# A change to a kernel

A Trainium2 kernel in raw Bass. Each change is traced through the code before it is run; then its result is given, and at the end why.

## The inputs

From the reference program:

~~~python
kernel_name = 'mk_vit_tower_d1_tok_img4096_r4_6351e1'
~~~

The reference program's inputs, by name, type and shape:

~~~text
x: float32 [32, 128, 64, 2]
L0_tok_log_dt: float32 [128]
L0_tok_B: float32 [128, 64, 2]
L0_tok_inv_A_real: float32 [128, 64]
L0_tok_A_imag: float32 [128, 64]
L0_attn_weight: float32 [1024, 1024]
L0_attn_bias: float32 [1024]
L0_ffn_W: float32 [1024, 1024]
L0_ffn_b: float32 [1024]
L0_ffn_A: float32 [4, 8, 1024]
L0_ffn_Bm: float32 [4, 1024, 8]
L0_ffn_Wr: float32 [4, 1024]
~~~

## The kernel

This version passes the check below. Parts that the changes do not touch are left out, as marked.

~~~python
from contextlib import ExitStack
from math import factorial, log, pi
import concourse.bass as bass
from concourse import mybir
F32 = mybir.dt.float32
F32R = mybir.dt.float32r
F16 = mybir.dt.float16
BF16 = mybir.dt.bfloat16
U32 = mybir.dt.uint32
ALU = mybir.AluOpType
ACT = mybir.ActivationFunctionType
AX = mybir.AxisListType
P = 128
C, H, N = 32, 128, 64
L = 1024
E, R = 4, 8
ER = E * R
G = ER + E
KB = L // P
HT = 8
TT = HT * C
TILES = H // HT
SUB = TT // P
HS = P // C
KL = 3 * ER + 2
HALF = L // 2
# ... lines 27 to 36 left out
LN2_HI = 0.693359375
LN2_LO = LN2 - LN2_HI
EXPS = 14
# ... lines 40 to 46 stand in the diff
PRE = EXPS + 40
def at_least(engine, semaphore, value):
    if isinstance(value, int) and value <= 0:
        return
    engine.wait_ge(semaphore, value)
def program(nc, x, log_dt, B, inv_A_real, A_imag, attn_w, attn_b, ffn_w, ffn_b, lora_a, lora_b,
            gate_w, out):
    with ExitStack() as ctx:
        def sb(name, shape, dt=F32):
            return ctx.enter_context(nc.sbuf_tensor(name, shape, dt))
        def sem(name):
            return ctx.enter_context(nc.semaphore(name))
# ... lines 59 to 63 left out
        lb = sb("lb", [KL, L], F32R)
        ident = sb("ident", [P, P])
        steps_b = sb("steps_b", [P, P])
        steps_a = sb("steps_a", [P, NA])
        half_pi = sb("half_pi", [P, 1])
        quarter = sb("quarter", [P, 1])
        eps = sb("eps", [P, 1])
        ones = sb("ones", [P, 2])
        q1 = sb("q1", [P, KB, H])
        q2 = sb("q2", [P, KB, H])
        z_re = sb("z_re", [P, H])
# ... lines 75 to 81 stand in the diff
        unscale = sb("unscale", [P, 2])
        x_raw = sb("x_raw", [P, SUB, 2, 2 * N])
        x_t = sb("x_t", [P, 2, TT])
        phase = sb("phase", [P, HT, P])
        decay = sb("decay", [P, HT, P])
        turn_u = sb("turn_u", [P, 2, HT, P])
# ... lines 88 to 93 left out
        h2_tok = sb("h2_tok", [P, SUB, L])
        xn = sb("xn", [P, L])
        x2 = sb("x2", [P, SUB, L])
        result = sb("result", [P, SUB, L])
        junk = sb("junk", [P, L], BF16)
        stat_1 = sb("stat_1", [P, 8])
        stat_2 = sb("stat_2", [P, 8])
# ... lines 101 to 103 left out
        lora_split = sb("lora_split", [P, KL], F32R)
        lora_t = sb("lora_t", [KL, P], F32R)
        params = sb("params", [P, 1280])
        spare = sb("spare", [P, L])
        stage = sb("stage", [P, KB, L])
# ... lines 109 to 115 stand in the diff
            return x1[:, :].bitcast(F16).rearrange("p (s k t) -> p s k t", s=2, k=KB)[:, part, :, :]
        def x2_part(i, part):
            return x2[:, i, :].bitcast(F16).rearrange("p (s k t) -> p s k t", s=2, k=KB)[:, part, :, :]
        ps_g1 = ctx.enter_context(nc.psum_tensor("ps_g1", [P, 2, HALF], F32))
        ps_g2 = ctx.enter_context(nc.psum_tensor("ps_g2", [P, 2, HALF], F32))
        ps_a = ctx.enter_context(nc.psum_tensor("ps_a", [P, 2, HALF], F32))
        ps_x = ctx.enter_context(nc.psum_tensor("ps_x", [P, HALF], F32))
        ps_p = ctx.enter_context(nc.psum_tensor("ps_p", [P, HALF], F32))
        def whole(ps):
            return ps[:, :, :].rearrange("p a b -> p (a b)")
# ... lines 126 to 133 left out
        s_pre_pe = sem("prologue_pe_done")
        s_q = sem("q_copied")
        s_wload = [sem(f"weight_block_loaded_{n}") for n in range(2 * KB)]
# ... lines 137 to 142 stand in the diff
        s_wt = sem("attn_weight_block_transposed")
        s_wf, s_wf_0 = sem("ffn_weight_transposed"), sem("first_ffn_rows_transposed")
        s_power = sem("weight_power_done")
        s_whi = sem("weight_hi_done")
        s_wlo = sem("weight_lo_done")
# ... lines 148 to 151 left out
        s_lbn = sem("lora_b_split")
        s_lbt = sem("lora_b_transposed")
        s_lb_sb = sem("lora_b_copied")
# ... lines 155 to 162 stand in the diff
        s_decay = sem("decay_ready")
        s_sin = sem("sines_ready")
        s_u = sem("u_ready")
# ... lines 166 to 171 left out
        s_ssq1, s_ssq2 = sem("square_sum1_ready"), sem("square_sum2_ready")
        s_log1, s_log2 = sem("log_var1_ready"), sem("log_var2_ready")
        s_y1, s_y2 = sem("rstd_guess1_ready"), sem("rstd_guess2_ready")
        s_nw1, s_nw2 = sem("newton1_done"), sem("newton2_done")
        s_xn1, s_xn2 = sem("normalised1_ready"), sem("normalised2_ready")
        s_hi1, s_hi2 = sem("x1_hi_ready"), sem("x2_hi_ready")
        s_lo1, s_lo2 = sem("x1_lo_ready"), sem("x2_lo_ready")
        s_x1, s_x2 = sem("x1_transposed"), sem("x2_transposed")
        s_g1 = sem("attn_product_done")
        s_h2 = sem("h2_ready")
# ... lines 182 to 195 left out
        attn_slots = [h2_tok[:, 0, :], h2_tok[:, 1, :], xn[:, :], x2[:, 0, :], x2[:, 1, :], result[:, 0, :],
                      result[:, 1, :], spare[:, :]]
        wg_rows, wg_norm_rows = spare[0:G, :], x1[0:G, :]
        def raw_block(n):
            return attn_slots[n] if n < KB else stage[:, n - KB, :]
# ... lines 201 to 214 stand in the diff
            return SPLITS.index(n) + 1
        area = {"y": y[:, :], "x1_tok": x1_tok[:, :], "params": params[:, :], "x1": x1[:, :],
                "m": m[:, :, :, :].rearrange("p a b c -> p (a b c)"),
# ... lines 218 to 252 left out
        lbn = params[:, KB * ER:KB * (ER + KL)].bitcast(F32R).rearrange("p (a b) -> p a b", b=KL)
# ... lines 254 to 262 left out
        def _(sp):
# ... lines 264 to 271 left out
            def turn_weights(first, end):
                for n in range(first, end):
                    for part, ready in enumerate((s_whi, s_wlo)):
                        sp.wait_ge(ready, split_done(n))
                        sp.dma_start_transpose(ffn_columns(n, part), ffn_split(n, part))\
                            .then_inc(s_wf_0 if n == KB else s_wf, 16)
            def turn_x1(t, i):
                at_least(sp, s_g1, 2 * t + i)
                sp.wait_ge(s_hi1, 2 * t + i + 1)
                sp.dma_start_transpose(x1_part(0), by_token(x1_tok[:, :], 0)).then_inc(s_x1, 16)
                sp.wait_ge(s_lo1, 2 * t + i + 1)
                sp.dma_start_transpose(x1_part(1), by_token(x1_tok[:, :], 1)).then_inc(s_x1, 16)
            def turn_x2(t, i):
                at_least(sp, s_g2, 2 * t + i - 1)
                sp.wait_ge(s_hi2, 2 * t + i + 1)
                sp.dma_start_transpose(x2_part(i, 0), by_token(x2_tok, 0)).then_inc(s_x2, 16)
                sp.wait_ge(s_lo2, 2 * t + i + 1)
                sp.dma_start_transpose(x2_part(i, 1), by_token(x2_tok, 1)).then_inc(s_x2, 16)
# ... lines 290 to 297 left out
            for n in range(KB):
                sp.dma_start(raw_block(n), attn_rows[n]).then_inc(s_wload[n], 16)
            load_x(0)
            sp.dma_start(bias_bc[:, :], attn_b.unsqueeze(0).broadcast_to((P, L))).then_inc(s_bias, 16)
            for n in range(KB, 2 * KB):
                sp.dma_start(raw_block(n), ffn_rows[n - KB]).then_inc(s_wload[n], 16)
# ... lines 304 to 308 left out
                             lora_b[:, j * P:(j + 1) * P, :].rearrange("e p r -> p e r")).then_inc(s_lb, 16)
            sp.dma_start(lbb, ffn_b.rearrange("(j p) -> p j", p=P),
                         allow_slow_non_contiguous=True).then_inc(s_lb, 16)
# ... lines 312 to 327 stand in the diff
                    if i == 0 and t + 2 < TILES:
                        load_x(t + 2)
                    if (t, i) != (TILES - 1, 1):
                        turn_x1(*after(t, i))
                    turn_x2(t, i)
            t = TILES - 1
            store(t, 0)
            for o in range(2):
                sp.wait_ge(s_result_last, o + 1)
                for q in range(HS if o == 0 else 2):
                    sp.dma_start(out_rows[HT * t + HS + q, :, o * HALF:(o + 1) * HALF],
                                 result[q * C:(q + 1) * C, 1, o * HALF:(o + 1) * HALF]).then_inc(s_out[1], 16)
            sp.wait_ge(s_out[0], 64 * TILES)
            sp.wait_ge(s_out[1], 64 * (TILES - 1) + 128)
        @block.tensor
        def _(pe):
            def turn_x(T):
                pe.wait_ge(s_x, 64 * T + 64)
                at_least(pe, s_xt_sb, T)
                for part in range(2):
                    for i in range(SUB):
                        rows = x_raw[:, i, :, :].rearrange("p d (n r) -> p r (d n)", r=2)[:, part, :]
                        mm = pe.transpose(ps_x[:, part * TT + i * P:part * TT + (i + 1) * P], rows,
                                          ident[:, :])
                mm.then_inc(s_xt, 1)
            def s4(T, i):
                if isinstance(T, int) and (T, i) == (0, 0):
                    pe.wait_ge(s_u_0, 1)
                else:
                    pe.wait_ge(s_u, T + 1)
                pe.wait_ge(s_m, 2 * T + i + 1)
                at_least(pe, s_xn1, 2 * T + i)
                for a in range(KB):
                    for q in range(HS):
# ... lines 362 to 372 stand in the diff
            def attn(t, i):
                pe.wait_ge(s_x1, 32 * (2 * t + i + 1))
                at_least(pe, s_h2, 2 * t + i)
                attn_part(t, i, range(KB)).then_inc(s_g1, 1)
            def add_squares(rows, ps_low, ps_high, first, last):
                for k in range(KB):
                    part = rows[:, k * P:(k + 1) * P]
                    mm = pe.matmul((ps_low, ps_high)[k // 4][:, k % 4 * P:(k % 4 + 1) * P], part, part,
                                   start=first and k % 4 == 0, stop=last and k % 4 == 3)
                return mm
            def square_attn(first, end):
                for n in range(first, end):
                    pe.wait_ge(s_wload[n], 16)
                    mm = add_squares(raw_block(n), ps_g2[:, 0, :], ps_g2[:, 1, :], n == 0, n == KB - 1)
                if end == KB:
                    mm.then_inc(s_norm, 1)
            def square_ffn(first, end):
                for n in range(first, end):
                    pe.wait_ge(s_wload[n], 16)
                    add_squares(raw_block(n), ps_x, ps_p, n == KB, False)
# ... lines 393 to 395 left out
            def turn_weight(n):
                for ps, ks in attn_pieces(n):
                    for k in range(ks.start, ks.stop):
                        mm = pe.transpose(ps[:, (k - ks.start) * P:(k - ks.start + 1) * P],
                                          raw_block(n)[:, k * P:(k + 1) * P], ident[:, :])
                mm.then_inc(s_wt, 1)
            def project(t, i):
# ... lines 403 to 405 left out
                for k in range(KB):
                    pe.matmul(ps_p[:, 0:2 * G], x2_hi[:, k, :], wg[:, k, :, :].rearrange("p a b -> p (a b)"),
                              start=k == 0, stop=False)
                    mm = pe.matmul(ps_p[:, 0:G], x2_lo[:, k, :], wg_hi[:, k, :], start=False, stop=k == KB - 1)
                mm.then_inc(s_proj, 1)
            def ffn_part(t, i, ks):
# ... lines 412 to 419 left out
            def turn_lora(t, i):
                pe.wait_ge(s_soft, 6 * (2 * t + i) + 6)
                pe.transpose(ps_p[0:KL, P:2 * P], lora_split[:, :].bitcast(F32), ident[:, :])\
                    .then_inc(s_lora_t, 1)
            def ffn_end(t, i):
                pe.wait_ge(s_lora_sb, 2 * t + i + 1)
                for o in range(2):
                    mm = pe.matmul(ps_g2[:, o, :], lora_t[:, :], lb[:, o * HALF:(o + 1) * HALF],
                                   start=False, stop=True)
                mm.then_inc(s_g2, 1)
            def turn_lora_a():
                pe.wait_ge(s_wg, 32)
                for k in range(KB):
                    mm = pe.transpose(ps_p[:, k * G:(k + 1) * G], wg_rows[:, k * P:(k + 1) * P], ident[0:G, 0:G])
# ... lines 434 to 442 stand in the diff
            pe.wait_ge(s_const, 3)
            pe.wait_ge(s_pre_dve, EXPS + 1)
            pe.transpose(ps_p[:, 0:P], zr.rearrange("p a b -> p (a b)"), ident[:, :]).then_inc(s_pre_pe, 1)
            pe.wait_ge(s_pre_dve, EXPS + 8)
            pe.transpose(ps_a[:, 0, 0:P], zt.rearrange("p a b -> p (a b)"), ident[:, :]).then_inc(s_pre_pe, 1)
            square_attn(2, KB)
            turn_x(0)
            pe.wait_ge(s_pre_act, 6)
            for first, dst, ready in ((0, ps_g1, PRE - 1), (N, ps_a, PRE)):
                pe.wait_ge(s_pre_dve, ready)
                for a in range(KB):
                    mm = pe.transpose(dst[:, a // 4, (a % 4) * P:(a % 4 + 1) * P], qn[:, a, first:first + 2 * N],
                                      ident[:, :])
                mm.then_inc(s_pre_pe, 1)
# ... lines 457 to 459 left out
            pe.wait_ge(s_pre_act, 3)
            square_ffn(KB, KB + 2)
            pe.wait_ge(s_diag, 1)
# ... lines 463 to 515 stand in the diff
            t = TILES - 1
            step(t, 0)
            attn(t, 1)
            project(t, 0)
            ffn_part(t, 0, range(0, 6))
            turn_lora(t, 0)
            ffn_part(t, 0, range(6, KB))
            ffn_end(t, 0)
            project(t, 1)
            pe.wait_ge(s_h2, 2 * TILES)
            for o in range(2):
# ... lines 527 to 533 left out
                pe.wait_ge(s_lora_sb, 2 * TILES)
                pe.matmul(ps_g1[:, o, :], lora_t[:, :], lb[:, cols], start=False, stop=True).then_inc(s_g2_last, 1)
        @block.scalar
        def _(act):
            def copy_x(T):
                act.wait_ge(s_xt, T + 1)
                at_least(act, s_terms, 4 * T)
# ... lines 541 to 566 stand in the diff
                act.preload_act_table_set("natural_log_exp_and_others")
            def square_1(T, i):
                act.wait_ge(s_nm1, 2 * T + i + 1)
                act.activation(junk[:, :], whole(ps_a), ACT.Square, bias=stat_1[:, 1:2],
                               accum_out=stat_1[:, 2:3]).then_inc(s_ssq1, 1)
            def square_2(t, i):
                act.wait_ge(s_nm2, 2 * t + i + 1)
                act.activation(junk[:, :], h2_tok[:, i, :], ACT.Square, bias=stat_2[:, 1:2],
                               accum_out=stat_2[:, 2:3]).then_inc(s_ssq2, 1)
            def rstd_guess(T, i, stat, ready, log, done):
                act.wait_ge(ready, 2 * T + i + 1)
                act.activation(stat[:, 3:4], stat[:, 2:3], ACT.Ln, bias=eps[:, :], scale=1 / L).then_inc(log, 1)
                act.wait_ge(log, 2 * T + i + 1)
                act.activation(stat[:, 4:5], stat[:, 3:4], ACT.Exp, scale=-0.5).then_inc(done, 1)
            def high_1(T, i):
                act.wait_ge(s_xn1, 2 * T + i + 1)
                at_least(act, s_x1, 32 * (2 * T + i))
                act.activation(by_token(x1_tok[:, :], 0), y[:, :], ACT.Copy).then_inc(s_hi1, 1)
            def high_2(t, i):
                act.wait_ge(s_xn2, 2 * t + i + 1)
                at_least(act, s_x2, 32 * (2 * t + i))
                act.activation(by_token(x2_tok, 0), xn[:, :], ACT.Copy).then_inc(s_hi2, 1)
            def gate_exp(t, i):
# ... lines 590 to 595 stand in the diff
                    act.wait_ge(s_wt, n + 1)
                    for ps, ks in attn_pieces(n):
                        a = act.activation(attn_columns(n, 0, ks), ps.rearrange("p (k o) -> p k o", o=P), ACT.Copy,
                                           scale=scale[:, 0:1])
                    a.then_inc(s_whi, 1)
# ... lines 601 to 610 stand in the diff
            act.wait_ge(s_small, 64)
            act.wait_ge(s_pre_dve, EXPS + 1)
            act.activation(th, zr[:, 0, :], ACT.Tanh, scale=0.5).then_inc(s_pre_act, 1)
            act.activation(ex, zr[:, 0, :], ACT.Exp).then_inc(s_pre_act, 1)
            act.wait_ge(s_pre_pe, 1)
            act.activation(z_re[:, :], ps_p[:, 0:P], ACT.Copy).then_inc(s_pre_act, 1)
# ... lines 617 to 620 left out
            act.activation(wexp, wexp, ACT.Exp).then_inc(s_pre_act, 1)
# ... lines 622 to 625 left out
            act.activation(cs, ph_k, ACT.Sin, bias=half_pi[:, :], scale=-BELOW_TWO_PI).then_inc(s_pre_act, 1)
            act.wait_ge(s_pre_pe, 2)
            act.activation(z_turn[:, :], ps_a[:, 0, 0:P], ACT.Copy).then_inc(s_pre_act, 1)
# ... lines 629 to 635 left out
            act.activation(q1[:, :, :].rearrange("p a b -> p (a b)"), whole(ps_g1), ACT.Copy).then_inc(s_q, 1)
            act.wait_ge(s_pre_pe, 4)
            act.activation(q2[:, :, :].rearrange("p a b -> p (a b)"), whole(ps_a), ACT.Copy).then_inc(s_q, 1)
            sines(0)
            first_decays(1)
            act.wait_ge(s_bias_dve, 1)
            act.activation(bias_bc[:, :], bias_bc[:, :], ACT.Identity, bias=bias_stat[:, 1:2],
                           accum_out=bias_stat[:, 2:3]).then_inc(s_bias_act, 1)
# ... lines 644 to 691 stand in the diff
                square_2(t, i)
# ... lines 693 to 699 stand in the diff
            t = TILES - 1
            step(t, 0, False)
            square_2(t, 1)
            rstd_guess(t, 1, stat_2, s_ssq2, s_log2, s_y2)
            gate_exp(t, 0)
            high_2(t, 1)
            gate_exp(t, 1)
# ... lines 707 to 711 left out
        def _(pool):
# ... lines 713 to 715 left out
                               pattern=[[-1, P]], channel_multiplier=1).then_inc(s_const, 1)
            pool.iota(steps_a[:, 2:NA], pattern=[[P, KB]], base=0, channel_multiplier=0,
# ... lines 718 to 741 stand in the diff
            def link(op, *args, **kwargs):
                at_least(dve, s_pre_dve, done[0])
# ... lines 744 to 822 left out
            def round_turns(T):
                dve.wait_ge(s_quarter, T + 1)
                dve.tensor_scalar(turn[:, :, :], phase[:, :, :], MAGIC, MAGIC, ALU.add, ALU.subtract)\
                    .then_inc(s_round, 1)
                dve.wait_ge(s_round, T + 1)
                dve.tensor_tensor(turn[:, :, :], turn[:, :, :], phase[:, :, :], ALU.subtract).then_inc(s_frac, 1)
            def make_u(T):
                dve.wait_ge(s_sin, T + 1)
                dve.wait_ge(s_decay, T + 1)
                at_least(dve, s_s4, 2 * T)
                dve.tensor_tensor(u[:, :, :], decay[:, :, :], turn[:, :, :], ALU.mult).then_inc(s_u, 1)
            def make_first_u(half):
                heads = slice(HS * half, HS * half + HS)
                dve.wait_ge(s_sin, 1)
                dve.wait_ge((s_decay_0, s_decay)[half], 1)
                dve.tensor_tensor(u[:, heads, :], decay[:, heads, :], turn[:, heads, :], ALU.mult)\
                    .then_inc((s_u_0, s_u)[half], 1)
            def make_m(T, i):
# ... lines 841 to 845 left out
                for part, dst in enumerate((m[:, i, :, :], m_im[:, :, :])):
# ... lines 847 to 850 left out
                    if isinstance(T, int) and J == 0:
                        dve.wait_ge(s_q, part + 1)
# ... lines 853 to 856 left out
            def keep_h(T, i):
                J = 2 * T + i
                dve.wait_ge(s_s4, J + 1)
                dve.scalar_tensor_tensor(out=h_tok[:, i, :], in0=whole(ps_a), scalar=1.0, in1=bias_bc[:, :],
                                         op0=ALU.mult, op1=ALU.add, accum_out=stat_1[:, 0:1]).then_inc(s_htok, 1)
                dve.wait_ge(s_htok, J + 1)
                dve.tensor_scalar(stat_1[:, 1:2], stat_1[:, 0:1], -1 / L, bias_stat[:, 3:4], ALU.mult, ALU.add)\
                    .then_inc(s_nm1, 1)
# ... lines 865 to 876 left out
            def normalise_1(T, i):
                J = 2 * T + i
                newton(J, stat_1, s_y1, s_nw1)
                at_least(dve, s_lo1, J)
                dve.tensor_scalar(y[:, :], whole(ps_a), stat_1[:, 1:2], stat_1[:, 7:8],
                                  ALU.add, ALU.mult).then_inc(s_xn1, 1)
            def low_1(T, i):
                dve.wait_ge(s_hi1, 2 * T + i + 1)
# ... lines 885 to 895 stand in the diff
                dve.tensor_scalar(stat_2[:, 1:2], stat_2[:, 0:1], -1 / L, None, ALU.mult).then_inc(s_nm2, 1)
            def normalise_2(t, i):
                j = 2 * t + i
                newton(j, stat_2, s_y2, s_nw2)
                at_least(dve, s_lo2, j)
                dve.tensor_scalar(xn[:, :], h2_tok[:, i, :], stat_2[:, 1:2], stat_2[:, 7:8], ALU.add, ALU.mult)\
                    .then_inc(s_xn2, 1)
            def low_2(t, i):
                dve.wait_ge(s_hi2, 2 * t + i + 1)
                at_least(dve, s_x2, 32 * (2 * t + i))
                dve.tensor_tensor(by_token(x2_tok, 1), xn[:, :], by_token(x2_tok, 0), ALU.subtract)\
                    .then_inc(s_lo2, 1)
            def gate_begin(t, i):
# ... lines 909 to 914 left out
                dve.tensor_reduce(stat_g[:, 0:1], proj[:, ER:G], AX.X, ALU.max).then_inc(s_soft, 1)
# ... lines 916 to 918 left out
            def gate_end(t, i):
# ... lines 920 to 930 left out
                dve.tensor_copy(lora_split[:, 0:2 * ER].rearrange("p (a b) -> p a b", a=2),
                                lora[:, :].unsqueeze(1).broadcast_to((P, 2, ER))).then_inc(s_soft, 1)
# ... lines 933 to 935 left out
            def copy_lora(t, i):
                dve.wait_ge(s_lora_t, 2 * t + i + 1)
                at_least(dve, s_g2, 2 * t + i)
                dve.tensor_copy(lora_t[:, :], ps_p[0:KL, P:2 * P]).then_inc(s_lora_sb, 1)
            def finish(t, i):
                dve.wait_ge(s_g2, 2 * t + i + 1)
                at_least(dve, s_out[i], 64 * t)
                dve.scalar_tensor_tensor(out=result[:, i, :], in0=whole(ps_g2), scalar=unscale[:, 1:2],
                                         in1=h2_tok[:, i, :], op0=ALU.mult, op1=ALU.add).then_inc(s_result, 1)
            def weight_norms(k, pieces):
                dve.wait_ge(s_norm, k + 1)
# ... lines 947 to 959 stand in the diff
                dve.wait_ge(s_wall, k + 2)
                dve.tensor_scalar(pw, top[:, k, 1:2], 1e-30, None, ALU.max).then_inc(s_power, 1)
# ... lines 962 to 971 left out
            def attn_lo(*blocks):
                for n in blocks:
                    dve.wait_ge(s_whi, split_done(n))
                    for ps, ks in attn_pieces(n):
                        a = dve.scalar_tensor_tensor(out=attn_columns(n, 1, ks),
                                                     in0=ps.rearrange("p (k o) -> p k o", o=P), scalar=scale[:, 0:1],
                                                     in1=attn_columns(n, 0, ks), op0=ALU.mult, op1=ALU.subtract)
                    a.then_inc(s_wlo, 1)
            def ffn_lo(*blocks):
                for n in blocks:
                    dve.wait_ge(s_whi, split_done(n))
                    dve.scalar_tensor_tensor(out=ffn_split(n, 1), in0=raw_block(n), scalar=scale[:, 1:2],
                                             in1=ffn_split(n, 0), op0=ALU.mult, op1=ALU.subtract).then_inc(s_wlo, 1)
# ... lines 985 to 991 left out
            def split_lora_b():
# ... lines 993 to 998 left out
                dve.tensor_copy(lbn[:, :, KL - 2:KL - 1], lbb.unsqueeze(2)).then_inc(s_lbn, 1)
# ... lines 1000 to 1013 left out
            dve.wait_ge(s_bias_dve, 2)
            keep_h(0, 0)
# ... lines 1016 to 1065 stand in the diff
                keep_h(*n)
                if following:
                    make_m(t + 1, i)
                normalise_1(*n)
                if waves:
                    round_turns(t + 1)
                low_1(*n)
                if waves:
                    make_u(t + 1)
                keep_h2(t, i)
                gate_begin(*b)
                normalise_2(t, i)
# ... lines 1078 to 1084 stand in the diff
            step(t, 0, False, False)
            finish(t - 1, 1)
            keep_h2(t, 1)
            gate_begin(t, 0)
            normalise_2(t, 1)
            gate_end(t, 0)
# ... lines 1091 to 1100 left out
def kernel(**inputs):
# ... lines 1102 to 1112 left out
    result = run_bass_kernel_spmd(nc, [arrays], core_ids=[0])
    return result.results[0]["out"]
~~~

## The check

Each version is built for the chip and then run in the instruction-level simulator with its race detector on. The run must end, and the outputs must be finite and agree with the reference within bounds. A version can fail by a data race, a semaphore race, a deadlock, NaN or inf, wrong values, a read of memory that it has not written, or a refusal by the build. The simulator fills memory that was never written with NaN and refuses most reads of bytes that still belong to an earlier tile.

## Change 1, to the kernel above

~~~diff
--- before.py
+++ after.py
@@ -40,7 +40,7 @@
 NOT_SIGN = 0x7FFFFFFF
 EXPONENT = 0x7F800000
 ROOT = 2.0 ** 64
-SPLITS = (0, 1, 2, 3, 8, 4, 9, 5, 6, 10, 7, 11, 12, 13, 14, 15)
+SPLITS = (0, 1, 2, 3, 4, 5, 6, 7, 8, 9, 10, 11, 12, 13, 14, 15)
 BELOW_PI = 3.1415925
 BELOW_TWO_PI = 6.283185
 NA = KB + 2
@@ -75,7 +75,7 @@
         z_turn = sb("z_turn", [P, H])
         bias_bc = sb("bias_bc", [P, L])
         bias_stat = sb("bias_stat", [P, 4])
-        norms = sb("norms", [P, 4])
+        norms = sb("norms", [P, 8])
         top = sb("top", [P, 2, 2])
         power = sb("power", [P, 2])
         scale = sb("scale", [P, 2])
@@ -109,7 +109,7 @@
         wg_hi, wg_lo = wg[:, :, 0, :], wg[:, :, 1, :]
         proj = params[:, 1100:1100 + G]
         turn, u = turn_u[:, 0, :, :], turn_u[:, 1, :, :]
-        x2_tok = stage[:, KB - 2, :]
+        x2_tok = stage[:, 0, :]
         def by_token(buffer, part):
             return buffer.bitcast(F16).rearrange("p (s l) -> p s l", s=2)[:, part, :]
         def x1_part(part):
@@ -137,6 +137,7 @@
         s_wg = sem("lora_a_loaded")
         s_wgn = sem("lora_a_loaded_for_norm")
         s_norm = sem("weight_squares_summed")
+        s_rows = sem("weight_row_squares_summed")
         s_diag = sem("weight_norms_read")
         s_top = sem("weight_top_over_blocks")
         s_wall = sem("weight_top_over_partitions")
@@ -155,8 +156,6 @@
         s_x = sem("x_loaded")
         s_xt = sem("x_transposed")
         s_xt_sb = sem("x_transposed_copied")
-        s_phase = sem("phase_ready")
-        s_arg = sem("exponent_ready")
         s_quarter = sem("quarter_turn_added")
         s_round = sem("whole_turns_ready")
         s_frac = sem("turn_fractions_ready")
@@ -201,14 +200,14 @@
         def attn_columns(n, part, ks):
             return (wa_hi, wa_lo)[part][:, ks, n * P:(n + 1) * P]
         def attn_pieces(n):
-            ps = (ps_g1, ps_g2, ps_g1, ps_g2, ps_a, None, ps_g2, None)[n]
+            ps = (ps_g1, ps_g2, ps_g1, ps_g2, ps_g2, None, ps_g2, None)[n]
             if ps is None:
                 return [(ps_x[:, :], slice(0, 4)), (ps_p[:, :], slice(4, KB))]
             return [(whole(ps), slice(0, KB))]
         def ffn_split(n, part):
-            if n < KB + 2:
-                return by_token((h2_tok, x2)[n - KB][:, 1, :], part)
-            return by_token(stage[:, n - KB - 2, :], part)
+            if n < KB + 4:
+                return by_token((h2_tok[:, 1, :], x2[:, 1, :], result[:, 0, :], result[:, 1, :])[n - KB], part)
+            return by_token(stage[:, n - KB - 3, :], part)
         def ffn_columns(n, part):
             return (wf_hi, wf_lo)[part][:, :, (n - KB) * P:(n - KB + 1) * P]
         def split_done(n):
@@ -312,16 +311,15 @@
             sp.wait_ge(s_norm, 2)
             turn_x1(0, 0)
             load_x(1)
-            turn_weights(KB, KB + 3)
             sp.wait_ge(s_wt, KB)
             load_lora_a(wg_rows, s_wg)
-            turn_weights(KB + 3, KB + 4)
             turn_x1(0, 1)
-            turn_weights(KB + 4, 2 * KB)
+            turn_weights(KB, KB + 5)
             turn_x2(0, 0)
+            turn_weights(KB + 5, 2 * KB)
             load_x(2)
+            turn_x2(0, 1)
             turn_x1(1, 0)
-            turn_x2(0, 1)
             for t in range(1, TILES):
                 for i in range(SUB):
                     store(t - 1, i)
@@ -362,11 +360,11 @@
                         mm = pe.matmul(ps_a[q * C:(q + 1) * C, a // 4, (a % 4) * P:(a % 4 + 1) * P],
                                        m[:, i, q, a * C:(a + 1) * C], u[:, HS * i + q, :], start=True, stop=True)
                 mm.then_inc(s_s4, 1)
-            def attn_part(t, i, ks, halves=(0, 1)):
+            def attn_part(t, i, ks, halves=(0, 1), ps=ps_g1):
                 for k in ks:
                     for part, ws in ((0, wa_hi), (0, wa_lo), (1, wa_hi)):
                         for o in halves:
-                            mm = pe.matmul(ps_g1[:, o, :], x1_part(part)[:, k, :], ws[:, k, o * HALF:(o + 1) * HALF],
+                            mm = pe.matmul(ps[:, o, :], x1_part(part)[:, k, :], ws[:, k, o * HALF:(o + 1) * HALF],
                                            start=k == 0 and part == 0 and ws is wa_hi,
                                            stop=k == KB - 1 and part == 1)
                 return mm
@@ -434,9 +432,10 @@
                 mm.then_inc(s_wg_t, 1)
             def turn_lora_b():
                 pe.wait_ge(s_lbn, 3)
+                pe.wait_ge(s_h2, 1)
                 for o in range(2):
                     for j in range(4):
-                        mm = pe.transpose(ps_g2[0:KL, o, j * P:(j + 1) * P], lbn[:, 4 * o + j, :].bitcast(F32),
+                        mm = pe.transpose(ps_g1[0:KL, o, j * P:(j + 1) * P], lbn[:, 4 * o + j, :].bitcast(F32),
                                           ident[:, :])
                     mm.then_inc(s_lbt, 1)
             square_attn(0, 2)
@@ -463,53 +462,59 @@
             turn_weight(1)
             pe.wait_ge(s_q, 2)
             s4(0, 0)
-            square_ffn(KB + 2, 2 * KB)
+            square_ffn(KB + 2, KB + 4)
             square_lora_a()
             pe.wait_ge(s_wlo, split_done(0))
             turn_weight(2)
             pe.wait_ge(s_wlo, split_done(1))
             turn_weight(3)
-            pe.wait_ge(s_xn1, 1)
+            pe.wait_ge(s_wlo, split_done(3))
             turn_weight(4)
             pe.wait_ge(s_diag, 2)
             turn_weight(5)
             pe.wait_ge(s_x1, 32)
-            pe.wait_ge(s_wlo, split_done(3))
             attn_part(0, 0, range(0, 1), (0,))
+            pe.wait_ge(s_wlo, split_done(4))
             turn_weight(6)
-            attn_part(0, 0, range(1, 5), (0,))
-            pe.wait_ge(s_wlo, split_done(4))
+            attn_part(0, 0, range(1, 2), (0,))
             s4(0, 1)
-            attn_part(0, 0, range(5, KB), (0,))
             pe.wait_ge(s_wlo, split_done(5))
             turn_weight(7)
+            attn_part(0, 0, range(2, KB), (0,))
             pe.wait_ge(s_wlo, split_done(7))
             attn_part(0, 0, range(KB), (1,)).then_inc(s_g1, 1)
             turn_x(1)
             turn_lora_a()
-            attn(0, 1)
+            pe.wait_ge(s_x1, 64)
+            attn_part(0, 1, range(KB), ps=ps_g2).then_inc(s_g1, 1)
             turn_lora_b()
-            s4(1, 0)
             pe.wait_ge(s_wg_hi, 1)
             pe.wait_ge(s_wg_lo, 1)
             project(0, 0)
             pe.wait_ge(s_lb_sb, 2)
             pe.wait_ge(s_wf_0, 32)
             pe.wait_ge(s_wf, 32 * (KB - 1))
-            ffn_part(0, 0, range(0, 6))
-            turn_lora(0, 0)
-            ffn_part(0, 0, range(6, KB))
-            ffn_end(0, 0)
+            pe.wait_ge(s_h2, 2)
+            def ffn(t, i):
+                ffn_part(t, i, range(0, 6))
+                turn_lora(t, i)
+                ffn_part(t, i, range(6, KB))
+                ffn_end(t, i)
             def step(t, i):
                 b = before(t, i)
                 s4(*after(t, i))
                 attn(t, i)
                 project(*b)
-                ffn_part(*b, range(0, 6))
-                turn_lora(*b)
-                ffn_part(*b, range(6, KB))
-                ffn_end(*b)
-            with pe.Fori(1, TILES - 1) as t:
+                ffn(*b)
+            ffn(0, 0)
+            s4(1, 0)
+            project(0, 1)
+            ffn(0, 1)
+            turn_x(2)
+            s4(1, 1)
+            attn(1, 0)
+            step(1, 1)
+            with pe.Fori(2, TILES - 1) as t:
                 turn_x(t + 1)
                 step(t, 0)
                 step(t, 1)
@@ -541,26 +546,21 @@
                 act.activation(x_t[:, :, :].rearrange("p a b -> p (a b)"), ps_x[:, :], ACT.Copy)\
                     .then_inc(s_xt_sb, 1)
             def phases(T):
+                at_least(act, s_frac, T)
                 for k in range(HT):
                     a = act.activation(phase[:, k, :], steps_b[:, :], ACT.Identity,
-                                       scale=z_turn[:, T * HT + k:T * HT + k + 1], bias=quarter[:, :])
+                                       scale=z_turn[:, bass.ds(T * HT + k, 1)], bias=quarter[:, :])
                 a.then_inc(s_quarter, 1)
             def first_decays(half):
                 for k in range(HS * half, HS * half + HS):
                     a = act.activation(decay[:, k, :], steps_b[:, :], ACT.Exp, scale=z_re[:, k:k + 1])
                 a.then_inc((s_decay_0, s_decay)[half], 1)
-            def second_decays():
-                act.wait_ge(s_u, 1)
+            def decays(T):
+                act.wait_ge(s_u, T)
                 for k in range(HT):
-                    a = act.activation(decay[:, k, :], steps_b[:, :], ACT.Exp, scale=z_re[:, HT + k:HT + k + 1])
+                    a = act.activation(decay[:, k, :], steps_b[:, :], ACT.Exp,
+                                       scale=z_re[:, bass.ds(T * HT + k, 1)])
                 a.then_inc(s_decay, 1)
-            def quarters(T):
-                act.wait_ge(s_phase, T - 1)
-                act.activation(phase[:, :, :], phase[:, :, :], ACT.Identity, bias=quarter[:, :])\
-                    .then_inc(s_quarter, 1)
-            def decays(T):
-                act.wait_ge(s_arg, T - 1)
-                act.activation(decay[:, :, :], decay[:, :, :], ACT.Exp).then_inc(s_decay, 1)
             def sines(T):
                 act.wait_ge(s_frac, T + 1)
                 act.activation(turn[:, :, :], turn[:, :, :], ACT.Sin, scale=-BELOW_TWO_PI).then_inc(s_sin, 1)
@@ -590,6 +590,12 @@
                 act.wait_ge(s_soft, 6 * (2 * t + i) + 2)
                 act.activation(gates[:, :], proj[:, ER:G], ACT.Exp, scale=unscale[:, 1:2], bias=stat_g[:, 1:2],
                                accum_out=stat_g[:, 2:3]).then_inc(s_gexp, 1)
+            def square_rows(*blocks):
+                for n in blocks:
+                    act.wait_ge(s_wload[n], 16)
+                    at_least(act, s_rows, n - KB - KB // 2)
+                    act.activation(junk[:, :], raw_block(n), ACT.Square,
+                                   accum_out=norms[:, n - KB:n - KB + 1]).then_inc(s_rows, 1)
             def attn_hi(*blocks):
                 for n in blocks:
                     act.wait_ge(s_power, 5)
@@ -601,10 +607,10 @@
             def ffn_hi(*blocks):
                 for n in blocks:
                     act.wait_ge(s_power, 10)
-                    if n < KB + 2:
-                        act.wait_ge(s_wt, (2, 5)[n - KB])
+                    if n < KB + 4:
+                        act.wait_ge(s_wt, (2, 5, 6, 7)[n - KB])
                     else:
-                        act.wait_ge(s_wlo, split_done(n - 2))
+                        act.wait_ge(s_wlo, split_done(n - 3))
                     act.activation(ffn_split(n, 0), raw_block(n), ACT.Copy, scale=scale[:, 1:2]).then_inc(s_whi, 1)
             act.preload_act_table_set("exp_and_others")
             act.wait_ge(s_fill, 1)
@@ -644,48 +650,48 @@
             attn_hi(0, 1)
             square_1(0, 0)
             rstd_guess(0, 0, stat_1, s_ssq1, s_log1, s_y1)
+            square_rows(12, 13)
             high_1(0, 0)
             attn_hi(2, 3)
-            ffn_hi(8)
-            attn_hi(4)
-            ffn_hi(9)
-            attn_hi(5, 6)
-            act.wait_ge(s_frac, 1)
-            phases(1)
+            square_rows(14, 15)
+            attn_hi(4, 5)
+            act.wait_ge(s_rows, KB // 2)
             square_1(0, 1)
             rstd_guess(0, 1, stat_1, s_ssq1, s_log1, s_y1)
-            ffn_hi(10)
-            attn_hi(7)
+            attn_hi(6, 7)
             high_1(0, 1)
-            ffn_hi(11, 12)
+            ffn_hi(8, 9, 10)
             copy_x(1)
-            second_decays()
             square_2(0, 0)
             rstd_guess(0, 0, stat_2, s_ssq2, s_log2, s_y2)
+            ffn_hi(11, 12)
+            act.wait_ge(s_wlo, split_done(8))
+            high_2(0, 0)
             ffn_hi(13, 14, 15)
-            act.wait_ge(s_wlo, split_done(14))
-            high_2(0, 0)
-            sines(1)
             act.wait_ge(s_wg_t, 1)
             act.activation(wg_hi, ps_p[:, 0:KB * G].rearrange("p (k o) -> p k o", o=G), ACT.Copy,
                            scale=scale[:, 1:2]).then_inc(s_wg_hi, 1)
+            phases(1)
+            square_2(0, 1)
+            rstd_guess(0, 1, stat_2, s_ssq2, s_log2, s_y2)
             for o in range(2):
                 act.wait_ge(s_lbt, o + 1)
-                act.activation(lb[:, o * HALF:(o + 1) * HALF], ps_g2[0:KL, o, :], ACT.Copy).then_inc(s_lb_sb, 1)
+                act.activation(lb[:, o * HALF:(o + 1) * HALF], ps_g1[0:KL, o, :], ACT.Copy).then_inc(s_lb_sb, 1)
+            high_2(0, 1)
+            gate_exp(0, 0)
+            decays(1)
+            sines(1)
             square_1(1, 0)
             rstd_guess(1, 0, stat_1, s_ssq1, s_log1, s_y1)
+            gate_exp(0, 1)
             high_1(1, 0)
-            gate_exp(0, 0)
-            square_2(0, 1)
-            rstd_guess(0, 1, stat_2, s_ssq2, s_log2, s_y2)
-            high_2(0, 1)
+            phases(2)
+            decays(2)
+            copy_x(2)
             def step(t, i, waves):
                 n = after(t, i)
                 square_1(*n)
                 rstd_guess(*n, stat_1, s_ssq1, s_log1, s_y1)
-                if waves:
-                    quarters(t + 1)
-                    decays(t + 1)
                 high_1(*n)
                 if waves:
                     sines(t + 1)
@@ -693,7 +699,17 @@
                 rstd_guess(t, i, stat_2, s_ssq2, s_log2, s_y2)
                 gate_exp(*before(t, i))
                 high_2(t, i)
-            with act.Fori(1, TILES - 1) as t:
+            square_1(1, 1)
+            rstd_guess(1, 1, stat_1, s_ssq1, s_log1, s_y1)
+            high_1(1, 1)
+            sines(2)
+            square_2(1, 0)
+            rstd_guess(1, 0, stat_2, s_ssq2, s_log2, s_y2)
+            high_2(1, 0)
+            step(1, 1, False)
+            with act.Fori(2, TILES - 1) as t:
+                phases(t + 1)
+                decays(t + 1)
                 copy_x(t + 1)
                 step(t, 0, True)
                 step(t, 1, False)
@@ -718,24 +734,12 @@
                       allow_small_or_imprecise_dtypes=True).then_inc(s_const, 1)
             pool.iota(steps_b[:, :], pattern=[[1, P]], base=0, channel_multiplier=0,
                       allow_small_or_imprecise_dtypes=True).then_inc(s_const, 1)
-            def wave(dst, z, T):
-                return pool.tensor_tensor(dst[:, :, :],
-                                          z[:, bass.ds(T * HT, HT)].unsqueeze(2).broadcast_to((P, HT, P)),
-                                          steps_b[:, :].unsqueeze(1).broadcast_to((P, HT, P)), ALU.mult)
-            def waves(T):
-                pool.wait_ge(s_frac, T)
-                wave(phase, z_turn, T).then_inc(s_phase, 1)
-                pool.wait_ge(s_u, T)
-                wave(decay, z_re, T).then_inc(s_arg, 1)
             def top_over_partitions(k):
                 pool.wait_ge(s_top, k + 1)
                 pool.partition_all_reduce(top[:, k, 1:2], top[:, k, 0:1], P, bass.bass_isa.ReduceOp.max)\
                     .then_inc(s_wall, 1)
             top_over_partitions(0)
             top_over_partitions(1)
-            waves(2)
-            with pool.Fori(1, TILES - 2) as t:
-                waves(t + 2)
         @block.vector
         def _(dve):
             done = [0]
@@ -885,11 +889,11 @@
                 at_least(dve, s_x1, 32 * (2 * T + i))
                 dve.tensor_tensor(by_token(x1_tok[:, :], 1), y[:, :], by_token(x1_tok[:, :], 0), ALU.subtract)\
                     .then_inc(s_lo1, 1)
-            def keep_h2(t, i):
+            def keep_h2(t, i, ps=ps_g1):
                 j = 2 * t + i
                 dve.wait_ge(s_g1, j + 1)
                 at_least(dve, s_result, j - 1)
-                dve.scalar_tensor_tensor(out=h2_tok[:, i, :], in0=whole(ps_g1), scalar=unscale[:, 0:1],
+                dve.scalar_tensor_tensor(out=h2_tok[:, i, :], in0=whole(ps), scalar=unscale[:, 0:1],
                                          in1=h_tok[:, i, :], op0=ALU.mult, op1=ALU.add,
                                          accum_out=stat_2[:, 0:1]).then_inc(s_h2, 1)
                 dve.wait_ge(s_h2, j + 1)
@@ -947,13 +951,16 @@
                 for j, ps in enumerate(pieces):
                     cols = slice(j * ps.shape[1], (j + 1) * ps.shape[1])
                     blocks = ps.shape[1] // P
+                    norm = 2 * k + j
                     a = dve.scalar_tensor_tensor(out=y[:, cols].rearrange("p (k o) -> p k o", o=P),
                                                  in0=ps.rearrange("p (k o) -> p k o", o=P), scalar=1.0,
                                                  in1=ident[:, :].unsqueeze(1).broadcast_to((P, blocks, P)),
-                                                 op0=ALU.mult, op1=ALU.mult, accum_out=norms[:, 2 * k + j:2 * k + j + 1])
+                                                 op0=ALU.mult, op1=ALU.mult, accum_out=norms[:, norm:norm + 1])
                 a.then_inc(s_diag, 1)
                 dve.wait_ge(s_diag, k + 1)
-                dve.tensor_reduce(top[:, k, 0:1], norms[:, 2 * k:2 * k + len(pieces)], AX.X, ALU.max)\
+                if k:
+                    dve.wait_ge(s_rows, KB // 2)
+                dve.tensor_reduce(top[:, k, 0:1], norms[:, (0, 2)[k]:(1, KB)[k]], AX.X, ALU.max)\
                     .then_inc(s_top, 1)
             def split_scales(k):
                 pw, sc, un = power[:, k:k + 1], scale[:, k:k + 1], unscale[:, k:k + 1]
@@ -1016,50 +1023,50 @@
             attn_lo(0, 1)
             normalise_1(0, 0)
             low_1(0, 0)
+            attn_lo(2, 3)
             dve.wait_ge(s_lo1, 1)
             weight_norms(1, [ps_x[:, :], ps_p[:, :]])
-            attn_lo(2, 3)
+            make_first_u(1)
             split_scales(1)
-            ffn_lo(8)
-            make_first_u(1)
             make_m(0, 1)
-            attn_lo(4)
-            ffn_lo(9)
-            attn_lo(5)
+            attn_lo(4, 5)
             keep_h(0, 1)
             attn_lo(6)
-            ffn_lo(10)
+            normalise_1(0, 1)
             attn_lo(7)
-            normalise_1(0, 1)
-            ffn_lo(11)
             low_1(0, 1)
-            round_turns(1)
-            ffn_lo(12)
-            dve.wait_ge(s_wf_0, 32)
+            ffn_lo(8, 9, 10)
             keep_h2(0, 0)
             split_lora_b()
             dve.tensor_scalar(lora_split[:, KL - 2:KL], ones[:, 0:2], scale[:, 1:2], XSCALE, ALU.mult, ALU.mult)\
                 .then_inc(s_lbn, 1)
-            ffn_lo(13, 14)
+            ffn_lo(11)
             normalise_2(0, 0)
-            ffn_lo(15)
+            ffn_lo(12)
             low_2(0, 0)
-            make_m(1, 0)
-            make_u(1)
+            ffn_lo(13, 14, 15)
             dve.wait_ge(s_wg_hi, 1)
             dve.scalar_tensor_tensor(out=wg_lo, in0=ps_p[:, 0:KB * G].rearrange("p (k o) -> p k o", o=G),
                                      scalar=scale[:, 1:2], in1=wg_hi, op0=ALU.mult, op1=ALU.subtract)\
                 .then_inc(s_wg_lo, 1)
+            dve.wait_ge(s_wf_0, 32)
+            keep_h2(0, 1, ps_g2)
+            round_turns(1)
+            normalise_2(0, 1)
+            gate_begin(0, 0)
+            low_2(0, 1)
+            gate_end(0, 0)
+            make_m(1, 0)
+            copy_lora(0, 0)
+            make_u(1)
             make_m(1, 1)
+            finish(0, 0)
             keep_h(1, 0)
+            gate_begin(0, 1)
             normalise_1(1, 0)
+            gate_end(0, 1)
             low_1(1, 0)
-            gate_begin(0, 0)
-            keep_h2(0, 1)
-            gate_end(0, 0)
-            normalise_2(0, 1)
-            low_2(0, 1)
-            copy_lora(0, 0)
+            copy_lora(0, 1)
             def step(t, i, following, waves):
                 n, b = after(t, i), before(t, i)
                 finish(t - 1, i)
@@ -1078,7 +1085,27 @@
                 gate_end(*b)
                 low_2(t, i)
                 copy_lora(*b)
-            with dve.Fori(1, TILES - 1) as t:
+            finish(0, 1)
+            keep_h(1, 1)
+            make_m(2, 0)
+            normalise_1(1, 1)
+            round_turns(2)
+            low_1(1, 1)
+            make_u(2)
+            keep_h2(1, 0)
+            normalise_2(1, 0)
+            low_2(1, 0)
+            keep_h(2, 0)
+            make_m(2, 1)
+            normalise_1(2, 0)
+            low_1(2, 0)
+            keep_h2(1, 1)
+            gate_begin(1, 0)
+            normalise_2(1, 1)
+            gate_end(1, 0)
+            low_2(1, 1)
+            copy_lora(1, 0)
+            with dve.Fori(2, TILES - 1) as t:
                 step(t, 0, True, True)
                 step(t, 1, True, False)
             t = TILES - 1
~~~

### Trace

1. Hunks in order.
- `SPLITS` becomes 0..15 in order; `norms` grows to 8 columns; `x2_tok` moves from `stage[:, 6]` to `stage[:, 0]`.
- `s_rows` is added; `s_phase` and `s_arg` go.
- `attn_pieces(4)` moves from `ps_a` to `ps_g2`. `ffn_split` uses `h2_tok[1]`, `x2[1]`, `result[0]`, `result[1]` for blocks 8–11 and `stage[1..4]` for 12–15.
- SP's prologue is reordered.
- PE: `attn_part` gains `ps`; `turn_lora_b` writes `ps_g1`; blocks 12–15 leave `square_ffn`; tile 1 is peeled.
- ACT: `phases`/`decays` take register offsets and replace the Pool waves; `square_rows` is added; the order changes.
- Pool loses its waves. DVE: `keep_h2` gains `ps`, `weight_norms` changes its columns, the order changes, tile 1 is peeled.

2. Do the counts match `SPLITS`? ACT splits 0,1 / 2,3 / 4,5 / 6,7 / 8,9,10 / 11,12 / 13,14,15. DVE lows run 0,1 / 2,3 / 4,5 / 6 / 7 / 8,9,10 / 11 / 12 / 13,14,15. Both ascend, so `split_done(n)` = n+1 is exact.

3. Are staging bytes free when overwritten? Block 8 lands on attn slot 1, 9 on slot 4, 10 on slot 5, 11 on slot 6; the waits `(2, 5, 6, 7)` mean transposes 1, 4, 5, 6 are done. Block 12 goes to `stage[1]`, raw block 9, after `split_done(9)` = 10; block 15 goes to `stage[4]`, raw 12, after 13. `high_2(0, 0)` overwrites raw 8 after `act.wait_ge(s_wlo, split_done(8))`. PE's squares of these rows precede `s_power` 10. Closed.

4. Later owners of the same buffers. `keep_h2(0, 1, ps_g2)` writes `h2_tok[1]` after `s_wf_0` 32. `finish` writes `result` after `s_g2`, which follows PE's `s_wf` 224. `turn_x2(0, 1)` writes `x2[1]`, the source of block 9's transposes: its own `s_g2` bound is 0, and the `s_hi2` chain reaches `s_wf_0` and, by `high_2(0, 1)`, `s_x2` 32, but not `s_wf`. The two accesses are on one SP queue, with blocks 10–15 between them; the Trainium skill's DMA page says a later descriptor on one queue of one engine completes only after an earlier one finished reading. `high_2(0, 1)` waits for `s_x2` 32, and `turn_x2(0, 0)` is queued behind block 9's transposes, so this write after read is likely covered, though `s_wf` is not counted explicitly. A small residue remains.

5. PSUM. `turn_weight(4)` on `ps_g2` waits `split_done(3)` = 4, so block 3 is read out; `turn_weight(6)` waits 5. `attn_part(0,0)` on `ps_g1` half 0 follows the wait for 4: block 2 is out and columns 0–511 are split. Half 1 waits 8. `s4(0, 1)` on `ps_a` waits `s_xn1` 1, which replaces the removed wait. `turn_weight(5)` waits `s_diag` 2. Attention (0,1) on `ps_g2` follows the wait for 8, so block 6 is out.

6. `turn_lora_b` overwrites `ps_g1`: `pe.wait_ge(s_h2, 1)` closes it against `keep_h2(0, 0)`. `ffn(0, 0)` overwrites `ps_g2` after `s_h2` 2. `attn(1, 0)` reuses `ps_g1` after PE waited `s_lb_sb` 2. No bank is shared by two engines at these points.

7. Square sums. ACT writes `norms` 4–7, DVE columns 2 and 3; the reduce takes `2:8` after `s_diag` 2 and `s_rows` 4, so every column read is written. For k = 0 it takes `0:1`; the call itself is left out, while `square_attn` fills one tensor `ps_g2`, which fits one piece. `junk` rewrites are chained: waits 1, 2, 3 for blocks 13–15, then 4 before `square_1(0, 1)`. The values mix column sums of blocks 8–11 with row sums of 12–15; either bounds every element it covers, and `unscale` is built beside `scale`.

8. Early cycles? DVE `weight_norms(1)` needs `s_norm` 2 (PE, before `turn_weight(2)`) and `s_rows` 4 (ACT after `attn_hi(2, 3)`, which needs `s_wt` 4). PE's `turn_weight(3)` needs only `s_wlo` 2. Then PE's 6th transpose takes `s_diag` 2, incremented before DVE waits on `s_rows`. DVE `keep_h(0, 1)` needs `s4(0, 1)`; PE reaches it with `s_wlo` 5, already given by `attn_lo(4, 5)`. ACT `attn_hi(5)` needs `s_wt` 6, available. No cycle.

9. Middle. ACT: `ffn_hi(8, 9, 10)`, `square_2(0, 0)`, `ffn_hi(11, 12)`, `high_2(0, 0)`; DVE: lows 8–10, `keep_h2(0, 0)`, low 11, `normalise_2`, low 12, `low_2`. Each wait looks backward. SP turns 8–12, then `turn_x2(0, 0)`, then 13–15, then `load_x(2)`; `turn_x(1)` on PE precedes all its needs.
PE `ffn(0, 0)` needs `copy_lora(0, 0)`, which DVE issues after `make_m(1, 0)`; the latter needs `copy_x(1)`, issued long before. `gate_exp(0, 0)` follows `high_2(0, 1)`, while DVE's `gate_begin(0, 0)`, `low_2(0, 1)`, `gate_end` match. `s4(1, 0)` comes after `ffn(0, 0)` and needs `s_u` 2: `sines(1)` and `decays(1)` precede `square_1(1, 0)`. `gate_exp(0, 1)` sits before `high_1(1, 0)` on ACT; DVE has `gate_begin(0, 1)` first and `low_1(1, 0)` last. Closed.

10. Waves. `phases(T)` waits `s_frac` T, so `round_turns(T-1)` has read `phase`; `decays(T)` waits `s_u` T, given by `make_u(T-1)`. T = 1: `s_u` 1 from `make_first_u(1)`. T = 2: 2. Loop t = 2 issues T = 3 with `s_frac` 3 and `s_u` 3 from the peel; t = 14 issues T = 15, columns 120–127 of 128. `make_u(T)` wants `s_decay` T+1; T = 3 wants 4, and ACT has made 1+3.

11. Peeled tile 1. PE: `turn_x(2)`, `s4(1, 1)`, `attn(1, 0)`, `step(1, 1)`. DVE: `finish(0, 1)`, `keep_h(1, 1)` (`s_s4` 4), `make_m(2, 0)`, `make_u(2)`, `keep_h2(1, 0)` (`s_g1` 3), `keep_h(2, 0)` (`s_s4` 5), then gate (1,0). ACT matches. SP's loop at t = 1 supplies `turn_x1(1, 1)` on `s_g1` 3 and `turn_x2(1, 0)` on `s_g2` 1. At t = 2 DVE resumes with `finish(1, 0)` and PE's projections with `project(1, 1)`: continuous.

12. Legality. The new operand is a register-offset [P, 1] scale, `z_turn[:, bass.ds(T * HT + k, 1)]`, on ACT. The Trainium skill allows a per-partition pointer scale; it does not say whether its start may be in a register. `Square` without a bias into bf16 `junk`, and transposes to `ps_g1[0:KL]`, are ordinary. `norms` grows by 16 bytes a partition.

13. Forecast: no certain fault found. The residual risks are the register-offset scale and block 9's source in `x2[1]`. The riskiest new access, `turn_lora_b` into `ps_g1`, is closed by `pe.wait_ge(s_h2, 1)`; a pass is expected.

Verdict before the run: it passes the check (chance of passing: 75 in 100).

### Result

The version passed the check.

## Why change 1 passed

A near version deadlocked:

~~~text
DeadlockException: Deadlock detected!
simulate(): machine quiescent with 10 timeline(s) still parked — deadlock:
  Core 0: ACT waits for DVE, DVE waits for ACT.
  The program has branches, so an instruction said to be still to come may never run.
  Core 0: ACT is stuck at I-2380 (EventSemaphore, just before kernel.py:589): weight_lo_done (Sem138) is 13 and must be >= 15. DVE I-2993 (TensorScalarPtr, kernel.py:991) would add 1, but comes 1 instruction after I-2991, where DVE is stuck; 2 more instructions would add to it.
[cut]
~~~

From that version to this one:

~~~diff
--- before.py
+++ after.py
@@ -110,5 +110,5 @@
         proj = params[:, 1100:1100 + G]
         turn, u = turn_u[:, 0, :, :], turn_u[:, 1, :, :]
-        x2_tok = stage[:, KB - 2, :]
+        x2_tok = stage[:, 0, :]
         def by_token(buffer, part):
             return buffer.bitcast(F16).rearrange("p (s l) -> p s l", s=2)[:, part, :]
@@ -206,7 +206,7 @@
             return [(whole(ps), slice(0, KB))]
         def ffn_split(n, part):
-            if n < KB + 2:
-                return by_token((h2_tok, x2)[n - KB][:, 1, :], part)
-            return by_token(stage[:, n - KB - 2, :], part)
+            if n < KB + 4:
+                return by_token((h2_tok[:, 1, :], x2[:, 1, :], result[:, 0, :], result[:, 1, :])[n - KB], part)
+            return by_token(stage[:, n - KB - 3, :], part)
         def ffn_columns(n, part):
             return (wf_hi, wf_lo)[part][:, :, (n - KB) * P:(n - KB + 1) * P]
@@ -312,9 +312,8 @@
             turn_x1(0, 0)
             load_x(1)
-            turn_x1(0, 1)
-            turn_weights(KB, KB + 1)
             sp.wait_ge(s_wt, KB)
             load_lora_a(wg_rows, s_wg)
-            turn_weights(KB + 1, KB + 5)
+            turn_x1(0, 1)
+            turn_weights(KB, KB + 5)
             turn_x2(0, 0)
             turn_weights(KB + 5, 2 * KB)
@@ -609,8 +608,8 @@
                 for n in blocks:
                     act.wait_ge(s_power, 10)
-                    if n < KB + 2:
-                        act.wait_ge(s_wt, (2, 5)[n - KB])
+                    if n < KB + 4:
+                        act.wait_ge(s_wt, (2, 5, 6, 7)[n - KB])
                     else:
-                        act.wait_ge(s_wlo, split_done(n - 2))
+                        act.wait_ge(s_wlo, split_done(n - 3))
                     act.activation(ffn_split(n, 0), raw_block(n), ACT.Copy, scale=scale[:, 1:2]).then_inc(s_whi, 1)
             act.preload_act_table_set("exp_and_others")
@@ -667,5 +666,5 @@
             rstd_guess(0, 0, stat_2, s_ssq2, s_log2, s_y2)
             ffn_hi(11, 12)
-            act.wait_ge(s_wlo, split_done(14))
+            act.wait_ge(s_wlo, split_done(8))
             high_2(0, 0)
             ffn_hi(13, 14, 15)
~~~

The place most exposed is ACT's wait before `high_2(0, 0)`, which writes `x2_tok`. ACT issues `ffn_hi(13, 14, 15)` after it, and DVE issues `low_2(0, 0)` before `ffn_lo(13, 14, 15)`. Only 13 low splits (blocks 0–12) can therefore be done when ACT reaches this wait.

The passing version places `x2_tok` in `stage[:, 0, :]`, raw block 8, and waits `split_done(8)` = 9, which `ffn_lo(8, 9, 10)` already gives. The buffer is free because `ffn_split` puts blocks 8–11 in attention slots and 12–15 in `stage[1]` to `stage[4]`.

The near version kept `stage[:, KB - 2, :]`, raw block 14, so it waited `split_done(14)` = 15. The message agrees: `weight_lo_done (Sem138) is 13 and must be >= 15`. ACT could not issue highs 13–15 or `high_2(0, 0)`; DVE was likely stuck at `low_2(0, 0)`, and its next low split also needed ACT. Moving `x2_tok` alone would have collided: near `ffn_split(10)` used `stage[0]`.

The deciding rule, from the code and message: an engine's wait must not need an increment that depends on its own later instructions.

On a chip. No chip run of this version is shown, and a pass in the simulator leaves that open.

The trace in hindsight. The forecast was right. Steps 3 and 9 decided it: step 3 ties `x2_tok` to `split_done(8)`, and step 9 sets ACT's order against DVE's, though it gives no 9 against 13.

Step 3 is false in one phrase, "PE's squares of these rows precede `s_power` 10". Block 15 overwrites `stage[4]`, raw block 12, whose squares ACT takes in `square_rows(12, 13)`; `s_rows` 4 before the reduce orders that read. The other recounted numbers hold.

Step 13 chose `turn_lora_b`, not the wait that broke nearby. The pass settles, for the simulator, step 4's residue on `x2[1]` and the register-offset scale. Step 7's single piece, step 8's source of `s_norm` 2 and step 9's `make_m` rested on left-out lines.

To carry over. When a prologue is reordered and a buffer reused, compare the count awaited before the overwrite with the most the producer can reach given what the waiting engine has issued so far. Move the buffer, the staging map and the wait together.
